# A change to a kernel

A Trainium2 kernel in raw Bass. Each change is traced through the code before it is run; then its result is given, and at the end why.

## The inputs

From the reference program:

~~~python
kernel_name = 'mk_recurrent_d1_jaxref_r4_57a778'
~~~

The reference program's inputs, by name, type and shape:

~~~text
L0_attn_x: float32 [16, 512, 256]
L0_attn_ln0_w: float32 [256]
L0_attn_ln0_b: float32 [256]
L0_attn_ln1_w: float32 [256]
L0_attn_ln1_b: float32 [256]
L0_attn_ln2_w: float32 [256]
L0_attn_ln2_b: float32 [256]
L0_attn_time_decay: float32 [256]
L0_attn_time_first: float32 [256]
L0_attn_tmk: float32 [256]
L0_attn_tmv: float32 [256]
L0_attn_tmr: float32 [256]
L0_attn_Wk: float32 [256, 256]
L0_attn_Wv: float32 [256, 256]
L0_attn_Wr: float32 [256, 256]
L0_attn_Wo: float32 [256, 256]
L0_attn_cmk: float32 [256]
L0_attn_cmr: float32 [256]
L0_attn_Wfk: float32 [1024, 256]
L0_attn_Wfr: float32 [256, 256]
L0_attn_Wfv: float32 [256, 1024]
L0_ffn_Wg: float32 [256, 8]
L0_ffn_W1: float32 [8, 256, 512]
L0_ffn_W2: float32 [8, 512, 256]
~~~

## The kernel

This version passes the check below. Parts that the changes do not touch are left out, as marked.

~~~python
from contextlib import ExitStack
import concourse.bass as bass
from concourse import mybir
F32 = mybir.dt.float32
I32 = mybir.dt.int32
F32R = mybir.dt.float32r
ALU = mybir.AluOpType
ACT = mybir.ActivationFunctionType
AX_X = mybir.AxisListType.X
ds = bass.ds
P = 128
ROUTER_ROUNDS = 3
BIT_ROUND = 4
SELECT_ROUND = BIT_ROUND + 7
# ... lines 15 to 21 stand in the diff
        self.eng, self.sem, self.per_run, self.run, self.waited = eng, sem, per_run, run, waited
        self.k = 0
    def then(self, ins):
        ins.then_inc(self.sem, 1)
        self.k += 1
        return self.k
    def wait(self, k=None):
        self.eng.wait_ge(self.sem, self.run * self.per_run + (self.k if k is None else k))
        if not isinstance(self.run, int):
            self.eng.sem_inc(self.waited)
    def end(self):
        assert self.k == self.per_run, (self.k, self.per_run)
def rwkv_times_moe(nc, x, xT, vec, ln0_w, ln0_b, WkT, WvT, WrT, WoT, WfkT, WfrT, WfvT, Wg, W1, W2,
                   consts, tile_iota, token_ids, pad_rows, sorted_list, xs_rows, out):
    T, C = x.shape
    SEQ = 512
    NB = T // SEQ
    CH = C // P
    J = SEQ // P
# ... lines 41 to 43 left out
    E, _, F = W1.shape
# ... lines 45 to 47 left out
    NT = sorted_list.shape[0] // P
    NCH = NTILE // J
    LT = NTILE // (NB - LIST_ROUND)
    assert CH == 2 and J == 4 and E * NCH == P and NT >= NTILE + E - 1 and NT % RING == 0
    assert NB == 4 * (ROUTER_ROUNDS + 1) and BIT_ROUND == ROUTER_ROUNDS + 1 and NTILE % LT == 0
    with ExitStack() as ctx:
# ... lines 54 to 57 left out
        s_ring = sb("s_ring", [P, 4 * J * C])
# ... lines 59 to 63 left out
        w0_bc = sb("w0_bc", [P, C])
        b0_bc = sb("b0_bc", [P, C])
# ... lines 66 to 77 left out
        mv1 = sb("mv1", [P, J, 2])
# ... lines 79 to 84 left out
        mix_hi, mix_lo = (sb(n, [P, CH, SEQ], F32R) for n in ("mix_hi", "mix_lo"))
# ... lines 86 to 89 left out
        def part(n):
            at[0] += n
            assert at[0] <= ARENA
            return arena[:, at[0] - n:at[0]]
        first_dead = at[0]
        mixA = part(3 * CH * SEQ).rearrange("p (m c t) -> p m c t", m=3, c=CH)
        kvs = part(3 * CH * SEQ).rearrange("p (m c t) -> p m c t", m=3, c=CH)
        E1 = part(CH * SEQ).rearrange("p (c t) -> p c t", c=CH)
        E2 = part(CH * SEQ).rearrange("p (c t) -> p c t", c=CH)
# ... lines 99 to 112 stand in the diff
        wk, wv, wr, wo, wfr = (part(CH * C).rearrange("p (k n) -> p k n", k=CH) for _ in range(5))
        wfk = kf2.rearrange("p h t -> p (h t)")[:, 0:CH * HID].rearrange("p (k n) -> p k n", k=CH)
        wfv = part(HC * C).rearrange("p (k n) -> p k n", k=HC)
        DESK = 10240
        desk = sb("desk", [P, DESK])
        xa = [desk[:, i * 1024:(i + 1) * 1024].rearrange("p (j c) -> p j c", j=J) for i in range(2)]
        xta = [desk[:, 2048 + i * 1024:3072 + i * 1024].rearrange("p (k t) -> p k t", k=CH) for i in range(2)]
        ra = 4096
        NE = NTILE * E
# ... lines 122 to 126 left out
        logits, probs, work, pexp, selT, oneT, win, mask8 = (routing() for _ in range(8))
# ... lines 128 to 145 left out
        rows = ring(2 * C, RING)
        xn_t = ring(C, 2)
        xnT = [a.rearrange("p (k t) -> p k t", k=CH) for a in ring(C, 2)]
        w1_t = [a.rearrange("p (k f) -> p k f", k=CH) for a in ring(CH * F, 2)]
        hT_t = [a.rearrange("p (f t) -> p f t", f=FK) for a in ring(F, 2)]
        th_t = ring(C, 2)
        out_t = ring(C, RING)
        list_sb = sb("list_sb", [P, NT, 4], I32)
        row_idx = [sb(f"row_idx{i}", [P, 1], I32) for i in range(RING)]
        s_idx = sb("s_idx", [P, RING], I32)
        out_idx = [sb(f"out_idx{i}", [P, 1], I32) for i in range(RING)]
        info_t = [sb(f"info_t{i}", [P, 4]) for i in range(RING)]
        psT = ctx.enter_context(nc.psum_tensor("psT", [P, 2, 512], F32))
        psM = ctx.enter_context(nc.psum_tensor("psM", [P, 3, 512], F32))
        psKV = ctx.enter_context(nc.psum_tensor("psKV", [P, 2, 512], F32))
        psR = ctx.enter_context(nc.psum_tensor("psR", [P, 512], F32))
        names = """waited params_in ident_in consts_in xa_in0 xa_in1 xta_in0 xta_in1 weights_in proj_w_in wg_in halved
# ... lines 163 to 169 stand in the diff
        kf_done relu_done sq_done fr_done sigf_done kv_done s_done s_mult rstd1_step rstd2_step
        rows_zeroed idx_ready s_idx_ready info_ready xn_done turned mlp_in_ready h_done gelu_done y_done tanh_done
        combine_step combined""".split()
        names += [f"{n}{i}" for n in ("gathered", "s_gathered") for i in range(RING)] + [f"rows_out{i}" for i in range(RING)]
        S = {n: sem(n) for n in names}
        def tile_row(b):
            return s_ring[:, ds((b & 3) * (J * C), J * C)]
        def wait_run(eng, s, value):
# ... lines 178 to 183 stand in the diff
        y_ps = [psM[:, 2, 0:C], psR[:, 0:C]]
        def steps(eng, step, first=-3):
            for t in range(first, RING):
                step(t, t % RING, t // RING)
            with eng.Fori(1, NT // RING - 1) as g:
                for i in range(RING):
                    step(RING * g + i, i, g)
            for t in range(NT - RING, NT):
# ... lines 192 to 194 left out
        def _(sp):
            def load_tokens(n):
                if n >= 2:
                    sp.wait_ge(S["a_stats"], n - 1)
                sp.dma_start(xa[n % 2], xrows[:, n * J:(n + 1) * J, :]).then_inc(S[f"xa_in{n % 2}"], 16)
            def load_channels(n):
                if n >= 2:
                    sp.wait_ge(S["logits_done"], n - 1)
                sp.dma_start(xta[n % 2], xT_k[:, :, n * SEQ:(n + 1) * SEQ]).then_inc(S[f"xta_in{n % 2}"], 16)
            def load_weights(ready, *pairs):
                for w_sb, w_dram in pairs:
                    sp.dma_start(w_sb, w_dram.rearrange("(k p) n -> p k n", p=P)).then_inc(S[ready], 16)
            def load_x(b):
                sp.dma_start(x_in, xrows[:, ds(b * J, J), :]).then_inc(S["x_in"], 16)
            def copy_x(b):
                sp.dma_start(xs_store[:, ds(b * J, J), 0:C], xrows[:, ds(b * J, J), :]).then_inc(S["x_out"], 16)
            def x_free(b):
                wait_run(sp, S["embedded"], b)
            def store_s(b):
                wait_run(sp, S["s_done"], b + 1)
                sp.dma_start(xs_store[:, ds(b * J, J), C:2 * C],
                             tile_row(b).rearrange("p (j c) -> p j c", j=J)).then_inc(S["s_out"], 16)
            load_tokens(0)
            sp.dma_start(x_in, xrows[:, 0:J, :]).then_inc(S["x_in"], 16)
            load_tokens(1)
            sp.dma_start(cst[:], consts[:, 0:5 * P].rearrange("p (i q) -> p i q", i=5)).then_inc(S["ident_in"], 16)
            sp.dma_start(wg_sb.rearrange("p (k e) -> p k e", k=CH),
                         Wg.rearrange("(k p) e -> p k e", p=P)).then_inc(S["wg_in"], 16)
            sp.dma_start(vecs[:], vec.rearrange("(c p) n -> p c n", p=P)).then_inc(S["params_in"], 16)
            sp.dma_start(w0_bc[:], ln0_w.partition_broadcast(P)).then_inc(S["params_in"], 16)
            sp.dma_start(b0_bc[:], ln0_b.partition_broadcast(P)).then_inc(S["params_in"], 16)
# ... lines 226 to 231 left out
            load_weights("weights_in", (wo, WoT), (wfv, WfvT), (wfk, WfkT), (wfr, WfrT))
            sp.dma_start(erev, consts[:, 5 * P:5 * P + E]).then_inc(S["consts_in"], 16)
            sp.dma_start(iota_sb[0:1, :], tile_iota).then_inc(S["consts_in"], 16)
            sp.dma_start(ids_sb, token_ids).then_inc(S["consts_in"], 16)
            sp.dma_start(sorted_list, pad_rows).then_inc(S["pads_out"], 16)
            x_free(1)
            load_x(1)
            for n in (4, 5):
# ... lines 240 to 260 stand in the diff
                             W2[e].rearrange("(k p) f -> p k f", p=P)).then_inc(S["w2_in"], 16)
            store_s(NB - 3)
            for b in range(NB - 5, NB):
                copy_x(b)
            sp.wait_ge(S["list_scattered"], 16 * NTILE)
            sp.dma_start(list_sb[:].rearrange("p n w -> p (n w)"),
                         sorted_list.rearrange("(p n) w -> p (n w)", p=P)).then_inc(S["list_in"], 16)
            sp.wait_ge(S["att_done"], CH * NB)
            for e in range(E):
                sp.dma_start(w1_sb.rearrange("p (e k f) -> p e k f", e=E, k=CH)[:, e],
                             W1[e].rearrange("(k p) f -> p k f", p=P)).then_inc(S["w1_in"], 16)
            store_s(NB - 2)
            store_s(NB - 1)
        @block.gpsimd
        def _(pool):
            pool.memset(minus_half[:], -0.5).then_inc(S["pool_const"], 1)
            pool.wait_ge(S["pool_const"], 1)
            mv = mvA.rearrange("p (n s) -> p n s", s=2)
            sv = small.rearrange("p (k n) -> p k n", n=NTILE)
            def norm_scales(g, first, last):
                st = Steps(pool, S["pow_ready"], 8, g, S["waited"])
                n = slice(first * J, (last + 1) * J)
                mean, var, half = mv[:, n, 0], mv[:, n, 1], minus_half[:, n]
# ... lines 284 to 303 left out
            def add_to_list(b, half):
                wait_run(pool, S["list_cur"], b - (LIST_ROUND - 1))
                if isinstance(b, int) and b == LIST_ROUND:
# ... lines 307 to 309 left out
                                            info_cur[:, j, :], None).then_inc(S["list_scattered"], 16)
            def rstd(b, stats, mv, lnw, cf, step, ready):
                st = Steps(pool, S[step], 2, b, S["waited"])
                wait_run(pool, S[stats], b + 1)
                pool.tensor_scalar(lnw[:, 0], mv[:, :, 1], EPS, 1.0, ALU.add, ALU.mult)
                st.then(pool.tensor_scalar(lnw[:, 1], mv[:, :, 0], -1.0, 0.0, ALU.mult, ALU.add))
                st.wait()
                st.then(pool.tensor_tensor(cf[:, 0], lnw[:, 0], minus_half[:, 0:J], ALU.pow))
# ... lines 318 to 323 stand in the diff
                rstd(b, "ln2_stats", mv2, lnw2, cf2, "rstd2_step", "cf2_ready")
            def zero_rows():
                pool.wait_ge(S["att_done"], CH * NB)
# ... lines 327 to 342 stand in the diff
            for b in range(ROUTER_ROUNDS):
                round_(b)
                norm_scales(b + 2, 4 * b + 4, 4 * b + 7)
# ... lines 346 to 354 stand in the diff
                                        bass.IndirectOffsetOnAxis(row_idx[i][:, 0:1], axis=0),
                                        bounds_check=T - 1, oob_is_err=False).then_inc(S[f"gathered{i}"], 16)
            def gather_s(t):
                pool.wait_ge(S["s_idx_ready"], 1)
                pool.indirect_dma_start(rows[t][:, C:2 * C], None, xs_rows.rearrange("t (h c) -> (t h) c", h=2),
                                        bass.IndirectOffsetOnAxis(s_idx[:, t:t + 1], axis=0),
                                        bounds_check=2 * T - 1, oob_is_err=False).then_inc(S[f"s_gathered{t}"], 16)
            def scatter(t, i):
# ... lines 363 to 367 left out
            for t in range(RING):
                gather(t, t, slice(0, C), x[:, :])
            pool.wait_ge(S["x_out"], 16 * NB)
            pool.wait_ge(S["s_out"], 16 * NB)
            for t in range(RING):
                gather_s(t)
            with pool.Fori(0, NT // RING - 1) as g:
# ... lines 375 to 382 left out
        def _(act):
            act.wait_ge(S["params_in"], 48)
            act.activation(wneg[:], vecs[:, :, V["decay"]], ACT.Exp).then_inc(S["decay_exp"], 1)
            def norm0(b):
                wait_run(act, S["fetched"], b + 1)
                wait_run(act, S["x_in"], 16 * b + 16)
                for j in range(J):
                    ins = act.activation(x_in[:, j], x_in[:, j], ACT.Identity,
                                         scale=stats_cur[:, j, 0:1], bias=stats_cur[:, j, 1:2])
                ins.then_inc(S["x0_ready"], 1)
            def norm(b, cf, cf_ready, ready):
                wait_run(act, S[cf_ready], b + 1)
                xs = tile_row(b)
                for j in range(J):
                    ins = act.activation(hn[:, j], xs[:, j * C:(j + 1) * C], ACT.Identity,
                                         scale=cf[:, 0, j:j + 1], bias=cf[:, 1, j:j + 1])
                ins.then_inc(S[ready], 1)
            def affine(b, tr_done, w, bias, ready):
                wait_run(act, S[tr_done], b + 1)
                for c in range(CH):
                    act.activation(hT[:, c, 1:SEQ + 1], psT[:, c, :], ACT.Identity,
                                   scale=vecs[:, c, V[w]:V[w] + 1], bias=vecs[:, c, V[bias]:V[bias] + 1]
                                   ).then_inc(S[ready], 1)
            def norm1(b):
                if not (isinstance(b, int) and b < 2):
                    wait_run(act, S["tr2_done"], b - 1)
                norm(b, cf1, "cf1_ready", "hn1_ready")
            def affine1(b):
                if not (isinstance(b, int) and b < 2):
                    wait_run(act, S["mixr2_done"], b - 1)
                affine(b, "tr1_done", "ln1_w", "ln1_b", "h1_ready")
            def norm2(b):
                if not (isinstance(b, int) and b == NB - 1):
                    wait_run(act, S["tr1_done"], b + 2)
                norm(b, cf2, "cf2_ready", "hn2_ready")
            def affine2(b):
                if not (isinstance(b, int) and b == NB - 1):
                    wait_run(act, S["mix1_done"], 2 * b + 4)
                    wait_run(act, S["mixr1_done"], b + 2)
# ... lines 422 to 432 left out
            def exponents(b, c):
                wait_run(act, S["pre_done"], b * CH + (c + 1))
                act.activation(E2[:, c], qb[c], ACT.Relu, bias=wneg[:, c:c + 1]).then_inc(S["relu2_done"], 1)
            def exps(b):
                act.activation(E1, E1, ACT.Exp).then_inc(S["exp_done"], 1)
                wait_run(act, S["relu2_done"], b * CH + CH)
                act.activation(E2, E2, ACT.Exp, scale=-1.0).then_inc(S["exp_done"], 1)
            def logs(b):
                for c in range(CH):
                    wait_run(act, S["state_done"], b * CH + (c + 1))
                    act.activation(lb[c][:, 1:SEQ + 1], lb[c][:, 1:SEQ + 1], ACT.Ln).then_inc(S["log_done"], 1)
            def shares(b):
                for c in range(CH):
                    wait_run(act, S["gap_done"], b * CH + (c + 1))
                    act.activation(E1[:, c], qb[c], ACT.Tanh, scale=-0.5, bias=half_w[:, c:c + 1]
                                   ).then_inc(S["past_done"], 1)
                for c in range(CH):
                    act.activation(E2[:, c], qb[c], ACT.Tanh, scale=-0.5, bias=half_u[:, c:c + 1]
# ... lines 451 to 465 left out
                for u in range(2):
                    act.wait_ge(S["fr_done"], 2 * b + (u + 1))
                    act.activation(sigf[:, u * 512:(u + 1) * 512], psM[:, (HC + u) % 3, :],
                                   ACT.Tanh, scale=0.5).then_inc(S["sigf_done"], 1)
            def relus(b, *chunks):
                for h in chunks:
                    relu(b, h)
            def squares(b, *chunks):
# ... lines 474 to 482 stand in the diff
                        relus(b - 1, h)
                        squares(b - 1, h - 1)
                shares(b)
                if ffn:
                    relus(b - 1, 6, 7)
                    squares(b - 1, 5, 6, 7)
                if softmax:
                    act.wait_ge(S["route_exp_in"], 1)
                    act.activation(probs, logits, ACT.Exp).then_inc(S["route_exp_out"], 1)
                if ahead:
                    norm1(b + 1)
                if ffn:
# ... lines 495 to 502 stand in the diff
                    take_kvr(b + 1, 2, 4)
                affine2(b)
                for c in range(CH):
                    if ahead:
                        take_kvr(b + 1, 4 + c, 5 + c)
                        exponents(b + 1, c)
# ... lines 509 to 514 stand in the diff
            act.wait_ge(S["weights_in"], 16 * 4)
            act.activation(wfk_hi[:], wfk, ACT.Copy).then_inc(S["wfk_hi_done"], 1)
            take_kvr(0, 0, 2)
            norm0(1)
            take_kvr(0, 2, 4)
            exponents(0, 0)
            exponents(0, 1)
            exps(0)
            take_kvr(0, 4, 6)
            round_(0, ffn=False)
            with act.Fori(1, ROUTER_ROUNDS) as b:
                round_(b)
            round_(ROUTER_ROUNDS, softmax=True)
            with act.Fori(BIT_ROUND, NB - 2) as b:
                round_(b)
            round_(NB - 2, further=False)
            round_(NB - 1, ahead=False)
            relus(NB - 1, 0, 1)
            for h in range(2, HC):
                squares(NB - 1, h - 2)
                relus(NB - 1, h)
            sigmoid_fr(NB - 1)
            squares(NB - 1, HC - 2, HC - 1)
            def xn(t, i, g):
                act.wait_ge(S[f"gathered{i}"], g * 16 + 16)
                wait_run(act, S["info_ready"], t + 1)
                if not (isinstance(t, int) and t < 2):
                    wait_run(act, S["turned"], t - 1)
                nf = info_t[i]
                act.activation(xn_t[i % 2], rows[i][:, 0:C], ACT.Identity, scale=nf[:, 2:3], bias=nf[:, 3:4]
# ... lines 545 to 564 left out
            steps(act, step)
        @block.tensor
        def _(pe):
# ... lines 568 to 609 left out
            def turn(b, ready, done):
                wait_run(pe, S[ready], b + 1)
# ... lines 612 to 615 left out
            def turn1(b):
                if not (isinstance(b, int) and b < 2):
                    wait_run(pe, S["h2_ready"], CH * b - CH)
                turn(b, "hn1_ready", "tr1_done")
# ... lines 620 to 622 left out
            def project(b, *ms):
                for m in ms:
# ... lines 625 to 627 left out
                    else:
                        wait_run(pe, S["mixr1_done"], b + 1)
# ... lines 630 to 644 left out
            def project_out(b):
# ... lines 646 to 649 left out
                for j in range(J):
                    for c in range(CH):
                        ins = pe.matmul(psM[:, 1 + j // 2, (j % 2) * C:(j % 2 + 1) * C],
                                        att[:, c, j * P:(j + 1) * P], wo[:, c, :], start=(c == 0), stop=(c == CH - 1))
# ... lines 654 to 678 left out
            def receptance(b):
                wait_run(pe, S["mixr2_done"], b + 1)
                for u in range(2):
                    pe.wait_ge(S["relu_done"], b * HC + (HC + u - 2))
                    for j in (2 * u, 2 * u + 1):
                        for k in range(CH):
                            ins = pe.matmul(psM[:, (HC + u) % 3, (j % 2) * C:(j % 2 + 1) * C],
# ... lines 686 to 688 left out
            def channel_out(b, j):
# ... lines 690 to 693 left out
                for h in range(HC):
                    ins = pe.matmul(psKV[:, j // 2, (j % 2) * C:(j % 2 + 1) * C], kf2[:, h, j * P:(j + 1) * P],
                                    wfv[:, h, :], start=(h == 0), stop=(h == HC - 1))
                ins.then_inc(S["kv_done"], 1)
            def round_(b, extra, ffn=True, ahead=True):
                if ffn:
                    hidden(b - 1, extra, b)
                    receptance(b - 1)
                    channel_out(b - 1, 0)
                else:
                    extra(b, 0)
                if ahead:
                    turn1(b + 1)
                if ffn and ahead:
                    channel_out(b - 1, 1)
                project_out(b)
                if not ahead:
                    channel_out(b - 1, 1)
                extra(b, 1)
                if ahead:
                    project(b + 1, 0, 1)
                extra(b, 2)
                if ffn:
                    channel_out(b - 1, 2)
                turn2(b)
                if ahead:
                    project(b + 1, 2)
                if ffn:
                    channel_out(b - 1, 3)
                extra(b, 3)
# ... lines 724 to 733 left out
            round_(0, router_point, ffn=False)
            with pe.Fori(1, ROUTER_ROUNDS) as b:
                round_(b, router_point)
            round_(ROUTER_ROUNDS, softmax)
            with pe.Fori(BIT_ROUND, SELECT_ROUND) as b:
                round_(b, sum_bit)
            round_(SELECT_ROUND, route)
            with pe.Fori(LIST_ROUND, NB - 1) as b:
                round_(b, nothing)
            round_(NB - 1, nothing, ahead=False)
# ... lines 744 to 763 left out
            def mlp_out(t, i):
                src = expert_at[0:1, t:t + 1] if isinstance(t, int) else expert_at[0:1, ds(t, 1)]
                w = pe.value_load(src, min_val=0, max_val=(E - 1) * FK * C)
# ... lines 767 to 769 left out
                for f in range(FK):
                    ins = pe.matmul(y_ps[i % 2], hT_t[i % 2][:, f, :], w2_sb[:, ds(w + f * C, C)],
# ... lines 772 to 782 left out
            channel_out(NB - 1, 3)
            pe.wait_ge(S["w2_in"], 16 * E)
            pe.wait_ge(S["relu_done"], HC * NB)
            pe.wait_ge(S["sigf_done"], 2 * NB)
            mlp_in(0, 0)
            steps(pe, step, 0)
        @block.vector
        def _(v):
# ... lines 791 to 798 stand in the diff
                v.wait_ge(S["decay_exp"], 1)
                v.tensor_scalar(half_w[:], wneg[:], 0.5, None, ALU.mult)
                v.tensor_scalar(wneg[:], wneg[:], -1.0, None, ALU.mult)
# ... lines 802 to 808 stand in the diff
                v.tensor_tensor(wfk_lo[:], wfk, wfk_hi[:].bitcast(F32), ALU.subtract).then_inc(S["halved"], 1)
                v.wait_ge(S["halved"], 1)
            def router_weights():
                v.wait_ge(S["wg_mean"], 1)
                for k in range(CH):
                    ins = v.scalar_tensor_tensor(wgc[:, k * E:(k + 1) * E], psR[:, 0:E], -1.0 / C,
                                                 wg_sb[:, k * E:(k + 1) * E], ALU.mult, ALU.add)
                ins.then_inc(S["wg_ready"], 1)
# ... lines 817 to 840 left out
            over_e = lambda a: a.rearrange("p (t o) -> p t o", o=1).to_broadcast([P, NTILE, E])
            sm = lambda k: small[:, k * NTILE:(k + 1) * NTILE]
            def scores():
# ... lines 844 to 851 left out
                v.wait_ge(S["pow_ready"], 8 * (ROUTER_ROUNDS + 2))
                R.then(v.tensor_tensor(te(logits), te(logits), info[:, :, 2:3].to_broadcast([P, NTILE, E]), ALU.mult))
# ... lines 854 to 856 left out
                v.tensor_tensor(te(logits), te(logits), over_e(sm(6)), ALU.subtract).then_inc(S["route_exp_in"], 1)
# ... lines 858 to 872 left out
            t_f, bit, cand, kept, cnt = (tiny[:, k:k + 1] for k in range(5))
            def try_bit(b, point):
# ... lines 875 to 880 left out
                else:
                    wait_run(v, S["bit_summed"], (b - BIT_ROUND) * 4 + bits)
                    v.tensor_scalar(bit.bitcast(I32), bit.bitcast(I32), 1, None, ALU.logical_shift_right)
                    st.then(v.scalar_tensor_tensor(kept, psR[:, 0:1], float(CAP), cand, ALU.is_ge, ALU.mult))
                    st.wait()
                    st.then(v.tensor_tensor(t_f, t_f, kept, ALU.max))
# ... lines 887 to 901 left out
            def count_ties():
                v.wait_ge(S["bit_summed"], 30)
                v.wait_ge(S["bit_counted"], 30)
                R.then(v.scalar_tensor_tensor(kept, psR[:, 0:1], float(CAP), cand, ALU.is_ge, ALU.mult))
                R.wait()
                R.then(v.tensor_tensor(t_f, t_f, kept, ALU.max))
# ... lines 908 to 912 left out
                R.then(v.tensor_tensor_scan(win, ones[:, 0:1].to_broadcast([P, SEQ]), work, 0.0, ALU.mult, ALU.add))
            def select():
# ... lines 915 to 917 left out
                R.then(v.tensor_tensor(tiny[:, 8:9], tiny[:, 7:8], psR[:, 1:2], ALU.subtract))
# ... lines 919 to 923 left out
            def choose():
# ... lines 925 to 943 left out
                R.then(v.tensor_tensor(te(work), te(work),
                                       erev.rearrange("p (o e) -> p o e", o=1).to_broadcast([P, NTILE, E]), ALU.mult))
# ... lines 946 to 954 left out
            def place_tokens():
# ... lines 956 to 969 left out
                R.then(v.tensor_tensor(c8(4), c8(3), c8(2), ALU.subtract))
                R.wait()
                R.then(v.tensor_scalar(c8(5), c8(4), float(P), -1.0, ALU.mult, ALU.add))
                R.then(v.tensor_tensor(work, work, logits, ALU.subtract))
                R.wait()
                R.then(v.tensor_tensor(et(work), et(work), c8(5).rearrange("p (e o) -> p e o", o=1).to_broadcast([P, E, NTILE]),
# ... lines 976 to 994 left out
                R.then(v.tensor_tensor(tw3, iota_sb[0:1, :].rearrange("p (n o) -> p n o", o=1).to_broadcast([1, NT, E]),
                                       c8(3)[0:1, :].rearrange("p (o e) -> p o e", o=1).to_broadcast([1, NT, E]), ALU.is_ge))
# ... lines 997 to 1003 left out
            def list_part(b):
                n = b - LIST_ROUND
                if not (isinstance(b, int) and b == LIST_ROUND):
# ... lines 1007 to 1009 left out
                              info[:].rearrange("p t w -> p (t w)")[:, ds(n * (4 * LT), 4 * LT)].bitcast(I32)
                              ).then_inc(S["list_cur"], 1)
            def listing(b, point):
                if point == 0:
                    list_part(b)
            def fetch(b):
                if not (isinstance(b, int) and b == 0):
                    wait_run(v, S["x0_ready"], b)
# ... lines 1018 to 1027 stand in the diff
                    ins = v.bn_aggr(mv[:, j], bnst[:, j])
                ins.then_inc(S[ready], 1)
# ... lines 1030 to 1036 stand in the diff
                for c in range(CH):
                    v.wait_ge(S[ready], CH * b + (c + 1))
                    st.then(v.tensor_tensor(dmix[:, c], hT[:, c, 1:SEQ + 1], hT[:, c, 0:SEQ], ALU.subtract))
                for i, (dst, m, done) in enumerate(outs):
                    for c in range(CH):
                        if i == 0:
                            st.wait(c + 1)
                        ins = v.scalar_tensor_tensor(dst[:, c], dmix[:, c], vecs[:, c, V[m]:V[m] + 1],
                                                     hT[:, c, 0:SEQ], ALU.mult, ALU.add)
# ... lines 1046 to 1050 left out
            def mix1(b):
                if not (isinstance(b, int) and b < 2):
                    wait_run(v, S["mix2_done"], b - 1)
                mix(b, "h1_ready", "mix1_step", [(mixA[:, 0], "tmk", "mix1_done"), (mixA[:, 1], "tmv", "mix1_done"),
                                                 (mixA[:, 2], "tmr", "mixr1_done")])
            def mix2(b):
                mix(b, "h2_ready", "mix2_step", [(kx, "cmk", "mixk_done"), (mixB_r, "cmr", "mixr2_done")])
                for c in range(CH):
                    v.wait_ge(S["mixk_hi"], CH * b + (c + 1))
                    ins = v.tensor_tensor(mix_lo[:, c], kx[:, c], mix_hi[:, c].bitcast(F32), ALU.subtract)
                ins.then_inc(S["mix2_done"], 1)
            def wkv_start(b):
                st = Steps(v, S["wkv_step"], WKV_STEPS, b, S["waited"])
                for c in range(CH):
                    v.wait_ge(S["kvr_ready"], b * (3 * CH) + (c + 1))
                    st.then(v.tensor_tensor_scan(pp[c][:, 1:SEQ + 1], wneg[:, c:c + 1].to_broadcast([P, SEQ]),
                                                 kvs[:, 0, c, :], -1e38, ALU.add, ALU.max))
                for c in range(CH):
                    st.wait(1 + c)
                    st.then(v.tensor_tensor(qb[c], pp[c][:, 0:SEQ], kvs[:, 0, c, :], ALU.subtract))
                for c in range(CH):
                    st.wait(3 + c)
                    v.tensor_scalar(E1[:, c], qb[c], wneg[:, c:c + 1], 0.0, ALU.add, ALU.min).then_inc(S["pre_done"], 1)
            def wkv_state(b):
                v.wait_ge(S["exp_done"], 2 * b + 2)
                for c in range(CH):
                    v.tensor_tensor_scan(lb[c][:, 1:SEQ + 1], E1[:, c], E2[:, c], 0.0, ALU.mult, ALU.add
                                         ).then_inc(S["state_done"], 1)
            def wkv_gap(b):
                for c in range(CH):
                    wait_run(v, S["log_done"], b * CH + (c + 1))
                    v.tensor_tensor(qb[c], qb[c], lb[c][:, 0:SEQ], ALU.add).then_inc(S["gap_done"], 1)
            def wkv_mix(b):
                st = Steps(v, S["wkv_step"], WKV_STEPS, b, S["waited"])
# ... lines 1085 to 1117 stand in the diff
                for c in range(CH):
                    st.wait(sums[c])
                    v.scalar_tensor_tensor(att[:, c], r[:, c], 1.0, E2[:, c], ALU.add, ALU.mult
                                           ).then_inc(S["att_done"], 1)
# ... lines 1122 to 1136 stand in the diff
                else:
                    extra(b, 1)
                wkv_mix(b)
                if not (isinstance(b, int) and b < 2):
                    extra(b, 1)
            def residual1(b):
                st = Steps(v, S["ln2_step"], 1, b, S["waited"])
                v.wait_ge(S["o_done"], b + 1)
                xs = tile_row(b)
                v.tensor_tensor(xs, xs, psM[:, 1:3, :].rearrange("p b n -> p (b n)"), ALU.add).then_inc(S["x2_done"], 1)
                wait_run(v, S["x2_done"], b + 1)
                moments(b, mv2, st, "ln2_stats")
                st.end()
            def gate_out(b):
                v.wait_ge(S["kv_done"], J * b + J)
                v.wait_ge(S["sigf_done"], 2 * b + 2)
                v.scalar_tensor_tensor(sigf, sigf, 1.0, psKV[:].rearrange("p b n -> p (b n)"), ALU.add, ALU.mult
                                       ).then_inc(S["s_mult"], 1)
            def residual2(b):
# ... lines 1156 to 1162 stand in the diff
                    v.wait_ge(S["params_in"], 48)
                v.tensor_tensor(x_in, x_in, over_j(w0_bc), ALU.mult).then_inc(S["scaled0"], 1)
            def embed_shift(b):
                wait_run(v, S["scaled0"], b + 1)
                v.tensor_tensor(tile_row(b).rearrange("p (j c) -> p j c", j=J), x_in, over_j(b0_bc), ALU.add
                                ).then_inc(S["embedded"], 1)
            def index_of(t):
                return list_sb[:, t, 0:1] if isinstance(t, int) else list_sb[:, ds(t, 1), 0:1].rearrange("p n w -> p (n w)")
            def take_index(t, i):
# ... lines 1172 to 1183 left out
            def round_(b, extra, ffn=True, ahead=True, further=True):
                wkv(b, extra, ahead, further)
                if ahead:
                    mix1(b + 1)
                residual1(b)
                extra(b, 2)
                if ahead:
                    wkv_start(b + 1)
                else:
# ... lines 1193 to 1198 stand in the diff
            fetch(0)
            statistics(1, 1, 0)
            embed_scale(0)
            embed_shift(0)
            moments1(0)
            statistics(2, 0, 1)
            statistics(3, 1, 1)
            decay_parts()
            mix1(0)
            v.wait_ge(S["pow_ready"], 16)
            fetch(1)
            wkv_start(0)
# ... lines 1211 to 1218 stand in the diff
                round_(b, try_bit)
            round_(SELECT_ROUND, route)
            round_(LIST_ROUND, route)
            with v.Fori(LIST_ROUND + 1, NB - 2) as b:
                round_(b, listing)
            round_(NB - 2, listing, further=False)
            round_(NB - 1, listing, ahead=False, further=False)
            gate_out(NB - 2)
            residual2(NB - 2)
            def mlp_input(t, i):
# ... lines 1229 to 1234 left out
                v.tensor_copy(xnT[i % 2].rearrange("p k t -> p (k t)"), psT[:, i % 2, 0:C]
                              ).then_inc(S["mlp_in_ready"], 1)
            def combine(t, i, g):
# ... lines 1238 to 1243 left out
                st.then(v.scalar_tensor_tensor(out_t[i], y_ps[i % 2], info_t[i][:, 1:2],
                                               rows[i][:, C:2 * C], ALU.mult, ALU.mult))
# ... lines 1246 to 1248 left out
                v.tensor_tensor(out_t[i], th, rows[i][:, 0:C], ALU.add).then_inc(S["combined"], 1)
# ... lines 1250 to 1267 left out
            steps(v, step, 0)
def kernel(**inputs):
# ... lines 1270 to 1274 left out
    T, C = x.shape
    E = a["L0_ffn_Wg"].shape[1]
    names = dict(ln1_w="ln1_w", ln1_b="ln1_b", ln2_w="ln2_w", ln2_b="ln2_b", decay="time_decay",
                 first="time_first", tmk="tmk", tmv="tmv", tmr="tmr", cmk="cmk", cmr="cmr")
# ... lines 1279 to 1283 left out
    NT = T // P + E
# ... lines 1285 to 1301 left out
    args = [nc.dram_tensor(n, v.shape, mybir.dt.from_np(v.dtype), kind="ExternalInput").ap() for n, v in feeds.items()]
    args.append(nc.dram_tensor("sorted_list", (NT * P, 4), I32, kind="Internal").ap())
    args.append(nc.dram_tensor("xs_rows", (T, 2 * C), F32, kind="Internal").ap())
    args.append(nc.dram_tensor("out_0_dram", (T, C), F32, kind="ExternalOutput").ap())
# ... lines 1306 to 1308 left out
~~~

## The check

Each version is built for the chip and then run in the instruction-level simulator with its race detector on. The run must end, and the outputs must be finite and agree with the reference within bounds. A version can fail by a data race, a semaphore race, a deadlock, NaN or inf, wrong values, a read of memory that it has not written, or a refusal by the build. The simulator fills memory that was never written with NaN and refuses most reads of bytes that still belong to an earlier tile.

## Change 1, to the kernel above

~~~diff
--- before.py
+++ after.py
@@ -15,7 +15,7 @@
 LIST_ROUND = SELECT_ROUND + 1
 RING = 6
 R_PEXP, R_COUNTS, R_SEL, R_ONEHOT, R_KEPT, R_ALL = 9, 13, 18, 30, 31, 54
-WKV_STEPS = 16
+WKV_STEPS = 14
 PARAMS = ["ln1_w", "ln1_b", "ln2_w", "ln2_b", "decay", "first", "tmk", "tmv", "tmr", "cmk", "cmr"]
 class Steps:
     def __init__(self, eng, sem, per_run, run, waited):
@@ -99,14 +99,13 @@
         qb = [part(SEQ) for _ in range(CH)]
         pp = [part(SEQ + 1) for _ in range(CH)]
         lb = [part(SEQ + 1) for _ in range(CH)]
-        yy = [part(SEQ + 1) for _ in range(CH)]
+        x_in = part(J * C).rearrange("p (j c) -> p j c", j=J)
         att = part(CH * SEQ).rearrange("p (c t) -> p c t", c=CH)
         dmix = part(CH * SEQ).rearrange("p (c t) -> p c t", c=CH)
         kx = part(CH * SEQ).rearrange("p (c t) -> p c t", c=CH)
         hT = part(CH * (SEQ + 1)).rearrange("p (c t) -> p c t", c=CH)
         hn = part(J * C).rearrange("p (j c) -> p j c", j=J)
         moe_end = at[0]
-        x_in = part(J * C).rearrange("p (j c) -> p j c", j=J)
         mixB_r = part(CH * SEQ).rearrange("p (c t) -> p c t", c=CH)
         kf2 = part(HC * SEQ).rearrange("p (h t) -> p h t", h=HC)
         sigf = part(J * C)
@@ -163,7 +162,7 @@
         a_step a_stats logits_done logits_kept wg_mean wg_ready decay_exp pool_const columns_set
         var_ready pow_ready bit_step bit_counted bit_summed route_step route_pe route_exp_in route_exp_out
         probs_turned routed pads_out list_cur list_scattered list_in w1_in w2_in
-        x_in x_out s_out fetched x0_ready scaled0 embedded moments_step ln1_stats cf1_ready hn1_ready tr1_done
+        x_in x_out s_out fetched x0_ready scaled0 embedded moments_step moments_begun ln1_stats cf1_ready hn1_ready tr1_done
         h1_ready mix1_step mix1_done mixr1_done proj_done kvr_ready wkv_step pre_done relu2_done exp_done att_done o_done
         state_done log_done gap_done past_done now_done
         x2_done ln2_step ln2_stats cf2_ready hn2_ready tr2_done h2_ready mix2_step mixk_done mixk_hi wfk_hi_done mix2_done mixr2_done
@@ -178,6 +177,7 @@
             eng.wait_ge(s, value)
             if not isinstance(value, int):
                 eng.sem_inc(S["waited"])
+        over_j = lambda a: a[:].rearrange("p (o c) -> p o c", o=1).to_broadcast([P, J, C])
         xT_k = xT.rearrange("(k p) t -> p k t", p=P)
         xrows = x.rearrange("(n p) c -> p n c", p=P)
         xs_store = xs_rows.rearrange("(n p) c -> p n c", p=P)
@@ -240,21 +240,18 @@
                 load_tokens(n)
                 load_channels(n)
             for b in range(ROUTER_ROUNDS):
-                if b + 2 == 4:
-                    store_s(0)
-                    sp.wait_ge(S["s_out"], 16)
                 x_free(b + 2)
                 load_x(b + 2)
                 for n in range(4 * b + 6, min(4 * b + 10, NB)):
                     load_tokens(n)
                     load_channels(n)
-            store_s(1)
+            store_s(0)
             with sp.Fori(5, NB) as b:
                 x_free(b)
-                wait_run(sp, S["s_out"], (b - 3) * 16)
                 load_x(b)
-                store_s(b - 3)
+                store_s(b - 4)
                 copy_x(b - 5)
+            store_s(NB - 4)
             sp.wait_ge(S["routed"], 1)
             for e in range(E):
                 sp.dma_start(w2_sb.rearrange("p (e k f) -> p e k f", e=E, k=FK)[:, e],
@@ -318,6 +315,18 @@
                 st.wait()
                 pool.tensor_tensor(cf[:, 1], lnw[:, 1], cf[:, 0], ALU.mult).then_inc(S[ready], 1)
                 st.end()
+            def embed_scale(b):
+                wait_run(pool, S["x0_ready"], b + 1)
+                if not (isinstance(b, int) and b == 2):
+                    wait_run(pool, S["moments_begun"], b)
+                pool.tensor_tensor(x_in, x_in, over_j(w0_bc), ALU.mult).then_inc(S["scaled0"], 1)
+            def embed_shift(b):
+                wait_run(pool, S["scaled0"], b + 1)
+                wait_run(pool, S["mixr1_done"], b)
+                if not (isinstance(b, int) and b < 4):
+                    wait_run(pool, S["s_out"], (b - 3) * 16)
+                pool.tensor_tensor(tile_row(b).rearrange("p (j c) -> p j c", j=J), x_in, over_j(b0_bc), ALU.add
+                                   ).then_inc(S["embedded"], 1)
             def rstd1(b):
                 rstd(b, "ln1_stats", mv1, lnw1, cf1, "rstd1_step", "cf1_ready")
             def rstd2(b):
@@ -327,16 +336,24 @@
                 for i in range(RING):
                     ins = pool.memset(rows[i], 0.0)
                 ins.then_inc(S["rows_zeroed"], 1)
-            def round_(b, listing=False, ahead=True):
+            def round_(b, listing=False, ahead=True, further=True):
+                first = isinstance(b, int) and b == 0
                 if listing:
                     add_to_list(b, 0)
+                if further and not first:
+                    embed_scale(b + 2)
                 if ahead:
                     rstd1(b + 1)
                 if listing:
                     add_to_list(b, 1)
                 if not ahead:
                     zero_rows()
+                if further and not first:
+                    embed_shift(b + 2)
                 rstd2(b)
+                if first:
+                    embed_scale(b + 2)
+                    embed_shift(b + 2)
             norm_scales(0, 0, 0)
             rstd1(0)
             norm_scales(1, 1, 3)
@@ -346,9 +363,10 @@
             with pool.Fori(ROUTER_ROUNDS, LIST_ROUND) as b:
                 round_(b)
             round_(LIST_ROUND, listing=True)
-            with pool.Fori(LIST_ROUND + 1, NB - 1) as b:
+            with pool.Fori(LIST_ROUND + 1, NB - 2) as b:
                 round_(b, listing=True)
-            round_(NB - 1, listing=True, ahead=False)
+            round_(NB - 2, listing=True, further=False)
+            round_(NB - 1, listing=True, ahead=False, further=False)
             def gather(t, i, columns=slice(0, 2 * C), source=xs_rows[:, :]):
                 wait_run(pool, S["idx_ready"], t + 1)
                 pool.indirect_dma_start(rows[i][:, columns], None, source,
@@ -474,9 +492,12 @@
                 for h in chunks:
                     square(b, h)
             def round_(b, ffn=True, ahead=True, softmax=False, further=True):
+                first = isinstance(b, int) and b == 0
                 if ffn:
                     relus(b - 1, 0, 1)
                     squares(b - 1, 0)
+                if further and not first:
+                    norm0(b + 2)
                 logs(b)
                 if ffn:
                     for h in range(2, 6):
@@ -495,8 +516,6 @@
                     sigmoid_fr(b - 1)
                 if ahead:
                     affine1(b + 1)
-                    if further:
-                        norm0(b + 2)
                     take_kvr(b + 1, 0, 2)
                 norm2(b)
                 if ahead:
@@ -509,6 +528,8 @@
                     split_mix(b, c)
                 if ahead:
                     exps(b + 1)
+                if first:
+                    norm0(2)
             norm0(0)
             norm1(0)
             affine1(0)
@@ -791,8 +812,7 @@
             v.memset(hT[:, :, 0:1], 0.0)
             for c in range(CH):
                 v.memset(pp[c][:, 0:1], -1e38)
-                v.memset(lb[c][:, 0:1], 0.0)
-                ins = v.memset(yy[c][:, 0:1], 0.0)
+                ins = v.memset(lb[c][:, 0:1], 0.0)
             ins.then_inc(S["columns_set"], 1)
             v.wait_ge(S["columns_set"], 1)
             def decay_parts():
@@ -802,7 +822,7 @@
                 v.tensor_scalar(half_u[:], vecs[:, :, V["first"]], 0.5, None, ALU.mult)
             def prepare():
                 v.wait_ge(S["weights_in"], 16 * 4)
-                v.tensor_scalar(wo.rearrange("p k n -> p (k n)"), wo.rearrange("p k n -> p (k n)"), 0.125, None, ALU.mult)
+                v.tensor_scalar(wo.rearrange("p k n -> p (k n)"), wo.rearrange("p k n -> p (k n)"), 0.25, None, ALU.mult)
                 v.tensor_scalar(wfv.rearrange("p k n -> p (k n)"), wfv.rearrange("p k n -> p (k n)"), 0.5, None,
                                 ALU.mult)
                 v.wait_ge(S["wfk_hi_done"], 1)
@@ -1018,10 +1038,12 @@
                 v.tensor_copy(stats_cur[:].rearrange("p j s -> p (j s)"),
                               stats0[:].rearrange("p t s -> p (t s)")[:, ds(b * (2 * J), 2 * J)]
                               ).then_inc(S["fetched"], 1)
-            def moments(b, mv, st, ready):
+            def moments(b, mv, st, ready, begun=None):
                 xs = tile_row(b)
                 for j in range(J):
                     ins = v.bn_stats(bnst[:, j], xs[:, j * C:(j + 1) * C])
+                    if j == 0 and begun:
+                        ins.then_inc(S[begun], 1)
                 st.then(ins)
                 st.wait()
                 for j in range(J):
@@ -1030,7 +1052,7 @@
             def moments1(b):
                 st = Steps(v, S["moments_step"], 1, b, S["waited"])
                 wait_run(v, S["embedded"], b + 1)
-                moments(b, mv1, st, "ln1_stats")
+                moments(b, mv1, st, "ln1_stats", "moments_begun")
                 st.end()
             def mix(b, ready, step, outs):
                 st = Steps(v, S[step], CH, b, S["waited"])
@@ -1085,33 +1107,29 @@
                 st.k = 2 * CH
                 val, r = kvs[:, 1], kvs[:, 2]
                 v.wait_ge(S["kvr_ready"], b * (3 * CH) + 3 * CH)
-                kept, fresh = [], []
+                kept, steps = [], []
                 for c in range(CH):
                     wait_run(v, S["past_done"], b * CH + (c + 1))
                     kept.append(st.then(v.tensor_scalar(pp[c][:, 1:SEQ + 1], E1[:, c], -0.5, 0.5, ALU.mult, ALU.add)))
                 for c in range(CH):
                     st.wait(kept[c])
-                    fresh.append(st.then(v.scalar_tensor_tensor(E1[:, c], E1[:, c], 1.0, val[:, c], ALU.add, ALU.mult)))
-                means = []
-                for c in range(CH):
-                    st.wait(fresh[c])
-                    means.append(st.then(v.tensor_tensor_scan(yy[c][:, 1:SEQ + 1], pp[c][:, 1:SEQ + 1], E1[:, c],
-                                                              0.0, ALU.mult, ALU.add)))
-                news = []
-                for c in range(CH):
-                    st.wait(means[c])
-                    news.append(st.then(v.scalar_tensor_tensor(val[:, c], val[:, c], 2.0, yy[c][:, 0:SEQ],
-                                                               ALU.mult, ALU.subtract)))
+                    steps.append(st.then(v.tensor_tensor(E1[:, c, 1:SEQ], val[:, c, 1:SEQ], val[:, c, 0:SEQ - 1],
+                                                         ALU.subtract)))
+                dist = []
+                for c in range(CH):
+                    st.wait(steps[c])
+                    dist.append(st.then(v.tensor_tensor_scan(lb[c][:, 1:SEQ + 1], pp[c][:, 0:SEQ], E1[:, c],
+                                                             0.0, ALU.mult, ALU.add)))
                 wait_run(v, S["now_done"], b * CH + CH)
-                steps_to = []
-                for c in range(CH):
-                    st.wait(news[c])
-                    steps_to.append(st.then(v.scalar_tensor_tensor(E2[:, c], E2[:, c], 1.0, val[:, c],
-                                                                   ALU.add, ALU.mult)))
+                back = []
+                for c in range(CH):
+                    st.wait(dist[c])
+                    back.append(st.then(v.scalar_tensor_tensor(E2[:, c], E2[:, c], -1.0, lb[c][:, 1:SEQ + 1],
+                                                               ALU.add, ALU.mult)))
                 sums = []
                 for c in range(CH):
-                    st.wait(steps_to[c])
-                    sums.append(st.then(v.scalar_tensor_tensor(E2[:, c], yy[c][:, 0:SEQ], 2.0, E2[:, c],
+                    st.wait(back[c])
+                    sums.append(st.then(v.scalar_tensor_tensor(E2[:, c], val[:, c], 2.0, E2[:, c],
                                                                ALU.mult, ALU.add)))
                 if not (isinstance(b, int) and b == 0):
                     wait_run(v, S["o_done"], b)
@@ -1122,15 +1140,21 @@
                 st.end()
             def wkv(b, extra, ahead, further):
                 wkv_state(b)
-                if ahead:
-                    embed_scale(b + 1)
+                first = isinstance(b, int) and b == 0
+                if first:
+                    embed_scale(1)
                 extra(b, 0)
                 wkv_gap(b)
+                if first:
+                    embed_shift(1)
                 if ahead:
-                    embed_shift(b + 1)
                     moments1(b + 1)
-                    if further:
-                        fetch(b + 2)
+                    if first:
+                        fetch(2)
+                    if isinstance(b, int) and b == 1:
+                        v.wait_ge(S["pow_ready"], 24)
+                    if further and not first and not (isinstance(b, int) and b == NB - 3):
+                        fetch(b + 3)
                 if not (isinstance(b, int) and b < 2):
                     gate_out(b - 2)
                     residual2(b - 2)
@@ -1156,7 +1180,6 @@
                 wait_run(v, S["s_mult"], b + 1)
                 xs = tile_row(b)
                 v.tensor_tensor(xs, xs, sigf, ALU.add).then_inc(S["s_done"], 1)
-            over_j = lambda a: a[:].rearrange("p (o c) -> p o c", o=1).to_broadcast([P, J, C])
             def embed_scale(b):
                 wait_run(v, S["x0_ready"], b + 1)
                 if isinstance(b, int) and b == 0:
@@ -1193,6 +1216,8 @@
                     first_indices()
                 extra(b, 3)
                 mix2(b)
+                if isinstance(b, int) and b == 0:
+                    fetch(3)
             statistics(0, 0, 0)
             router_weights()
             v.wait_ge(S["pow_ready"], 8)
@@ -1211,8 +1236,6 @@
             prepare()
             round_(0, router_point, ffn=False)
             for b in range(1, ROUTER_ROUNDS):
-                if b == 2:
-                    v.wait_ge(S["pow_ready"], 24)
                 round_(b, router_point)
             round_(ROUTER_ROUNDS, softmax)
             with v.Fori(BIT_ROUND, SELECT_ROUND) as b:
~~~

### Trace

1. The diff, in order.
 - WKV_STEPS goes from 16 to 14.
 - `yy` (2 x 513) leaves the arena. `x_in` (1024) takes its place, now below `moe_end`.
 - Semaphore `moments_begun` is new, and `over_j` moves to outer scope.
 - SP: `store_s(0)` follows the router loop, the loop stores `b - 4`, and `store_s(NB - 4)` comes after it.
 - Pool gains `embed_scale` and `embed_shift` for blocks 2 and up (`x_in`, `s_ring`, `scaled0`, `embedded`). Its one-trip loop is followed by static rounds 14 and 15.
 - ACT: `norm0(b + 2)` moves to the head of a round, with `norm0(2)` at the end of round 0.
 - DVE: the `yy` memset goes, `wo` is scaled by 0.25, `moments` increments `begun`, and `wkv_mix` is rewritten with a scan into `lb`.
 - DVE: embedding remains for blocks 0 and 1, `fetch` runs up to three blocks ahead, and the `pow_ready` 24 wait moves into round 1.

2. Step count. `wkv_start` makes 4 increments (two scans, two subtractions). `wkv_mix` makes kept, steps, dist, back and sums, 2 each, so 10. The sum 14 equals the constant, and `st.end()` holds. The local name `steps` is private to `wkv_mix`.

3. Algebra. With y the running mean and d = v - y, d[t+1] = v[t+1] - v[t] + p[t]·d[t]. `pp[c][:, 0:SEQ]` supplies p[t-1] at t. `back` is (E2 - 1)·d = -2(1-s)d, and `sums` adds 2v, giving 2·out. The factor r + 1 gives 4·out, and 0.25 matches.

4. Does element 0 spoil this? `E1[:, c, 0]` is not rewritten, and `pp[:, 0]` is -1e38. There `qb` is about -1e38, so Tanh gives 1 and E1[0] = 1. The scan starts with -1e38·0.0 + 1 = 1, finite. At t=0, E2 = 1, so E2 - 1 = 0 cancels d. For t=1, pp[1] = -0.5 + 0.5 = 0, so d[1] = v1 - v0. Element 0 does no harm.

5. Same-engine hazards in `wkv_mix`. E1 is rewritten after `st.wait(kept[c])`, the scan after `steps[c]`, and `back` after `dist[c]`. The `lb` scan overwrites what `wkv_gap` read, but `past_done` follows `gap_done`. Column `lb[:, 0]` stays zero from its memset. `sums` now reads `val` later than before. ACT refills it in `take_kvr(b + 1, 2, 4)`, which follows `norm2(b)`; that waits for `cf2_ready`, behind `ln2_stats`, `o_done` and the attention result. This is ordered.

6. `x_in` in the arena: its last user is `embed_shift(15)` in Pool round 13. `zero_rows` and the W1 loads wait for `att_done` at CH·NB, after it. `moe_end` drops by 2 floats; the layout above `first_dead` for the expert phase is left out, and no printed line makes those two floats matter.

7. Shared counters. `scaled0` and `embedded` take increments 1 and 2 from DVE, later ones from Pool. Pool's `embed_scale(2)` waits for `x0_ready` 3, which needs load 2, gated by `embedded` 2. No two increments compete. Pool reads `w0_bc` and `b0_bc` behind ACT's `params_in` 48. `embed_shift` waits for `scaled0` b + 1 before reading `x_in`, which meets the Trainium skill's warning (GPSIMD Engine Reference) about consecutive Pool instructions.

8. Ring and stores. `embed_shift(4)` waits for `s_out` 16, that is store 0. Can store 1 supply part of that count? It is issued in SP trip 5 after `x_free(5)`, which needs `embedded` 5, so no. A middle trip, b=9: shift(9) waits for 96, stores 0 to 5; store 6 is issued in trip 10 after `embedded` 10. Last, shift(15) waits for 192, stores 0 to 11; store 12 needs `s_done` 13, produced in DVE round 14 behind `moments1(15)`, which waits for `embedded` 16. This respects the skill's rule (DMA: Bandwidth & Descriptors) on two DMAs in flight sharing a semaphore. Stores cover 0 to 15 once each.

9. Could the moved store deadlock? In round 2, SP loads chunks 14 and 15 before store 0, needing `a_stats` 14 and `logits_done` 14. DVE's `extra(2, 1)` and PE's `extra(2, 1)` both precede work that needs `rstd2(2)`, which Pool reaches after shift(4). The body of `router_point` is left out; the printed order shows no cycle. Shift(4) also needs `mixr1_done` 4, from `mix1(3)`, which precedes `residual1(2)`. In the same way, `moments_begun` 3 for scale(3) comes from `moments1(2)`, which needs shift(2) only.

10. Fetches. DVE round 0 does fetch(2) and fetch(3), both in blocks 1 to 3, covered by `pow_ready` 16. Round 1 waits for 24 and does fetch(4). ACT's norm0(b + 2) needs fetch(b + 2), done in DVE round b - 1. A middle round, b=7, fetches 10. Round 12 is static and fetches 15, the last block, since NB = 16.

11. Round 13: which form does b have? The guard is `not (isinstance(b, int) and b == NB - 3)`. DVE reaches round 13 through `with v.Fori(LIST_ROUND + 1, NB - 2) as b: round_(b, listing)`, that is Fori(13, 14). The file itself allows for a Fori variable that is not an int: `wait_run` and `Steps.wait` test for that. With a runtime b the guard is true, `further` defaults to true, and `fetch(b + 3)` is fetch(16).

12. What does fetch(16) do? Its wait for `x0_ready` 16 can be met, since norm0(15) in ACT round 13 makes the sixteenth increment. So it does not hang. It then copies `ds(b * (2 * J), 2 * J)` = columns 128 to 135 of flattened `stats0`. Sixteen blocks of 4 tiles and 2 statistics fill columns 0 to 127. The declaration of `stats0` is left out, but its data ends at 128, so the read lies past it. The copy is unused later, so wrong values do not follow; the access itself is the fault. Whether a one-trip Fori hands out a plain int is not printed; only that would close this.

13. Weighing. The arithmetic, step count, ring reuse and SP order hold. The riskiest place is DVE round 13, where the exclusion tests for a Python int inside a Fori. On every schedule it forecasts a read beyond the per-block statistics, an out-of-bounds access.

Verdict before the run: it reads memory that it has not written, or goes out of bounds (chance of passing: 40 in 100).

### Result

The version deadlocked.

~~~text
DeadlockException: Deadlock detected!
simulate(): machine quiescent with 52 timeline(s) still parked — deadlock:
  core 0 I-1703: parked on SemWait { wait: SyncWait { sync_type: semaphore, id: 141, ant_name: Some("fetched"), wait_mode: sem_ge_imm, wait_value: Some(18), wait_reg: None }, receive_overhead_ns: 4 }
  core 0 I-203: parked on SemWait { wait: SyncWait { sync_type: semaphore, id: 187, ant_name: Some("s_done"), wait_mode: sem_ge_imm, wait_value: Some(14), wait_reg: None }, receive_overhead_ns: 0 }
  core 0 I-3396: parked on SemWait { wait: SyncWait { sync_type: semaphore, id: 182, ant_name: Some("relu_done"), wait_mode: sem_ge_imm, wait_value: Some(115), wait_reg: None }, receive_overhead_ns: 29 }
~~~

## Trying a fix

The message shows three of 52 parked timelines. `fetched` 18 is `norm0(17)` on ACT: `norm0(b)` waits for b + 1. Before the change `norm0(b + 2)` stood under `if ahead`; moved to the round's head, it tests only `further and not first`. `round_(NB - 1, ahead=False)` leaves `further` true, so b = 15 calls `norm0(17)`, though DVE fetches at most blocks 0 to 16. ACT stops after two relus of block 14, 114 in all, so `relu_done` 115 never comes; `s_done` 14, in `store_s(13)`, likely starves behind it. The last ACT round must pass `further=False`, as on Pool and DVE. DVE's loop round 13 may have a kindred slip: if b is a runtime value there, its guard misses it and permits `fetch(16)`. Passing `further=False` there ends fetches at 15 in either form.

~~~diff
--- before.py
+++ after.py
@@ -550,5 +550,5 @@
                 round_(b)
             round_(NB - 2, further=False)
-            round_(NB - 1, ahead=False)
+            round_(NB - 1, ahead=False, further=False)
             relus(NB - 1, 0, 1)
             for h in range(2, HC):
@@ -1244,5 +1244,5 @@
             round_(LIST_ROUND, route)
             with v.Fori(LIST_ROUND + 1, NB - 2) as b:
-                round_(b, listing)
+                round_(b, listing, further=False)
             round_(NB - 2, listing, further=False)
             round_(NB - 1, listing, ahead=False, further=False)
~~~

ACT then runs `norm0` for blocks 0 to 15 only, each matched by a fetch: round 12 makes `fetch(15)`, the sixteenth. Round 15 goes on to `logs` and the remaining relus, which release PE, the last residuals and the stores. No step count changes, and nothing printed waits for a seventeenth `fetched`. The remaining risk is the expert phase, which the deadlock hid: the shifted arena and left-out lines there could still show a race. Chance of passing: 84 in 100.

The patched version passed the check.

The run confirms the fault and its cure in the simulator; the patched version was not run on a chip. ACT's `further=False` removes a call for a block that does not exist, so no overlap and no part of the change is given up. The DVE hunk was not tested alone and is not proven necessary. It drops only a fetch that no later line uses, if the loop's b was a runtime value at all.

## Why change 1 failed

The rule comes from the code: a wait for at least a count ends only if the increments already made, with those of instructions that can still run, reach that count. DVE's fetches make at most 17 against the 18 asked for, and nothing after the stalled call on in-order ACT can add to them. Before the change, `if ahead:` around the call kept the last round from asking for another block, so the default `further=True` did no harm there. A chip would hang as well (not run); the Trainium skill's "Debugging Trainium Hangs" lists unsatisfiable semaphore waits as a usual cause.

The trace in hindsight. Step 10 went wrong. It says "ACT's norm0(b + 2) needs fetch(b + 2), done in DVE round b - 1" and then runs only DVE's side to its end. It assumed that ACT stops asking where DVE stops fetching. Step 1 had noted that `norm0(b + 2)` moved, but no step asked which guard the move dropped. Step 6 missed the same call: it names `embed_shift(15)` as the last user of `x_in`, while ACT's program still holds `norm0(17)`, which reads and writes `x_in`, in round 15.

Steps 11 to 13 settled on `fetch(16)` as an out-of-bounds read. The failing run got past DVE round 13, since ACT had reached block 14's relus, and it reported no such read. Whether `fetch(16)` ran there is not shown, and "its data ends at 128" gave no bound for the tile. The patched version rules that call out, so its pass does not settle the question either.

To carry over. When a call moves out from under a nested guard, evaluate the remaining guard for every call site, defaults included. At the last trip, compare the value its wait asks for with the total increments that all its producers make.
